# Moving the `routed` supergroup stores of the first layer's routing loop from the sync queue to the scalar engine's queue

A Trainium2 kernel in raw Bass, reviewed for correctness before it was run.

## The reference

~~~python
import numpy as np
import jax
import jax.numpy as jnp
def _softmax(x, axis=-1):
    return jax.nn.softmax(x, axis=axis)
def _gelu(x):
    return jax.nn.gelu(x, approximate=True)
def _silu(x):
    return jax.nn.silu(x)
def _sigmoid(x):
    return jax.nn.sigmoid(x)
def _layernorm(x, axis=-1, eps=1e-05):
    m = jnp.mean(x, axis=axis, keepdims=True)
    v = jnp.var(x, axis=axis, keepdims=True)
    return (x - m) / jnp.sqrt(v + eps)
def _scatter_add(tgt, idx, src, axis=0):
    return tgt.at[idx].add(src)
def _segment_sum(src, seg, n):
    return jax.ops.segment_sum(src, seg, n)
kernel_name = 'mk_gnn_resnorm_d2_gnn_r32_f36421'
def setup_inputs(seed: int=0):
    np.random.seed(seed)
    _w = jnp.asarray
    def _rec_inputs():
        import jax
        import jax.numpy as jnp
        _gk = jax.random.key(seed)
        x = 0.0002542 + 0.9999 * jax.random.normal(jax.random.fold_in(_gk, 1), (6250, 64), jnp.float32)
        src = jax.random.randint(jax.random.fold_in(_gk, 2), (100000,), 0, 6250, jnp.int32)
        dst = jax.random.randint(jax.random.fold_in(_gk, 3), (100000,), 0, 6250, jnp.int32)
        _o = jnp.argsort(dst, stable=True)
        src = src[_o]
        dst = dst[_o]
        edge_attr_32 = 0.000189758 + 1.00013 * jax.random.normal(jax.random.fold_in(_gk, 11), (100000, 32), jnp.float32)
        edge_type_2 = jax.random.randint(jax.random.fold_in(_gk, 13), (100000,), 0, 2, jnp.int32)
        return (x, src, dst, edge_attr_32, edge_type_2)
    x, src, dst, edge_attr_32, edge_type_2 = _rec_inputs()
    def _L0_gnn_setup():
        import jax, jax.numpy as jnp
        import numpy as np
        N_ENTITIES = 6250
        N_RELATIONS = 2
        EMBED_DIM = 64
        N_EDGES = 62500
        key = jax.random.key(seed)
        k1, k2, k3, k4, k5, k6, k7, k8 = jax.random.split(key, 8)
        edge_index = jax.random.randint(k1, (2, N_EDGES), 0, N_ENTITIES, dtype=jnp.int32)
        edge_type = jax.random.randint(k2, (N_EDGES,), 0, N_RELATIONS, dtype=jnp.int32)
        entity_emb = jax.random.normal(k3, (N_ENTITIES, EMBED_DIM), dtype=jnp.float32)
        relation_emb = jax.random.normal(k4, (N_RELATIONS, EMBED_DIM), dtype=jnp.float32)
        att_w = jax.random.normal(k5, (2 * EMBED_DIM, 1), dtype=jnp.float32) * 0.08
        att_b = jax.random.normal(k6, (1,), dtype=jnp.float32) * 0.08
        W_w = jax.random.normal(k7, (EMBED_DIM, EMBED_DIM), dtype=jnp.float32) * 0.12
        W_b = jax.random.normal(k8, (EMBED_DIM,), dtype=jnp.float32) * 0.12
        return {'edge_index': edge_index, 'edge_type': edge_type, 'entity_emb': entity_emb, 'relation_emb': relation_emb, 'att_w': att_w, 'att_b': att_b, 'W_w': W_w, 'W_b': W_b}
    _L0_gnn_all = _L0_gnn_setup()
    _L0_gnn_in = {k: v for k, v in _L0_gnn_all.items() if k in ('relation_emb', 'att_w', 'att_b', 'W_w', 'W_b')}
    del _L0_gnn_all
    def _L1_gnn_setup():
        import jax, jax.numpy as jnp
        import numpy as np
        N_NODES = 3125
        N_EDGES = 50000
        HID = 64
        EDIM = 32
        def _linear_params(key, fan_in, fan_out):
            kw, kb = jax.random.split(key)
            bound = 1.0 / np.sqrt(fan_in)
            w = jax.random.uniform(kw, (fan_in, fan_out), jnp.float32, -bound, bound)
            b = jax.random.uniform(kb, (fan_out,), jnp.float32, -bound, bound)
            return (w, b)
        key = jax.random.key(seed)
        ks = jax.random.split(key, 7)
        x = jax.random.normal(ks[0], (N_NODES, HID), jnp.float32)
        edge_index = jax.random.randint(ks[1], (2, N_EDGES), 0, N_NODES, jnp.int64)
        edge_attr = jax.random.normal(ks[2], (N_EDGES, EDIM), jnp.float32)
        ew1, eb1 = _linear_params(ks[3], 2 * HID + EDIM, HID)
        ew2, eb2 = _linear_params(ks[4], HID, HID)
        nw1, nb1 = _linear_params(ks[5], 2 * HID, HID)
        nw2, nb2 = _linear_params(ks[6], HID, HID)
        return {'x': x, 'edge_index': edge_index, 'edge_attr': edge_attr, 'ew1': ew1, 'eb1': eb1, 'ew2': ew2, 'eb2': eb2, 'nw1': nw1, 'nb1': nb1, 'nw2': nw2, 'nb2': nb2}
    _L1_gnn_all = _L1_gnn_setup()
    _L1_gnn_in = {k: v for k, v in _L1_gnn_all.items() if k in ('ew1', 'eb1', 'ew2', 'eb2', 'nw1', 'nb1', 'nw2', 'nb2')}
    del _L1_gnn_all
    return {'x': x, 'src': src, 'dst': dst, 'edge_attr_32': edge_attr_32, 'edge_type_2': edge_type_2, 'L0_gnn_relation_emb': _L0_gnn_in['relation_emb'], 'L0_gnn_att_w': _L0_gnn_in['att_w'], 'L0_gnn_att_b': _L0_gnn_in['att_b'], 'L0_gnn_W_w': _L0_gnn_in['W_w'], 'L0_gnn_W_b': _L0_gnn_in['W_b'], 'L1_gnn_ew1': _L1_gnn_in['ew1'], 'L1_gnn_eb1': _L1_gnn_in['eb1'], 'L1_gnn_ew2': _L1_gnn_in['ew2'], 'L1_gnn_eb2': _L1_gnn_in['eb2'], 'L1_gnn_nw1': _L1_gnn_in['nw1'], 'L1_gnn_nb1': _L1_gnn_in['nb1'], 'L1_gnn_nw2': _L1_gnn_in['nw2'], 'L1_gnn_nb2': _L1_gnn_in['nb2']}
def reference(x, src, dst, edge_attr_32, edge_type_2, L0_gnn_relation_emb, L0_gnn_att_w, L0_gnn_att_b, L0_gnn_W_w, L0_gnn_W_b, L1_gnn_ew1, L1_gnn_eb1, L1_gnn_ew2, L1_gnn_eb2, L1_gnn_nw1, L1_gnn_nb1, L1_gnn_nw2, L1_gnn_nb2):
    import jax
    import jax.numpy as jnp
    def _L0_gnn_ref(edge_index, edge_type, entity_emb, relation_emb, att_w, att_b, W_w, W_b):
        import jax, jax.numpy as jnp
        import numpy as np
        N_ENTITIES = 6250
        N_RELATIONS = 2
        EMBED_DIM = 64
        N_EDGES = 62500
        head = entity_emb[edge_index[0]]
        tail = entity_emb[edge_index[1]]
        rel = relation_emb[edge_type]
        head_rel = jnp.concatenate([head, rel], axis=-1)
        att_scores = jax.nn.sigmoid(head_rel @ att_w + att_b)
        neighbor_emb = att_scores * tail
        aggr_emb = jax.ops.segment_sum(neighbor_emb, edge_index[0], num_segments=N_ENTITIES)
        return jnp.tanh(aggr_emb @ W_w.T + W_b)
    def _L1_gnn_ref(x, edge_index, edge_attr, ew1, eb1, ew2, eb2, nw1, nb1, nw2, nb2):
        import jax, jax.numpy as jnp
        import numpy as np
        N_NODES = 3125
        N_EDGES = 50000
        HID = 64
        EDIM = 32
        def _linear_params(key, fan_in, fan_out):
            kw, kb = jax.random.split(key)
            bound = 1.0 / np.sqrt(fan_in)
            w = jax.random.uniform(kw, (fan_in, fan_out), jnp.float32, -bound, bound)
            b = jax.random.uniform(kb, (fan_out,), jnp.float32, -bound, bound)
            return (w, b)
        row, col = (edge_index[0], edge_index[1])
        edge_features = jnp.concatenate([x[row], x[col], edge_attr], axis=-1)
        h = jax.nn.relu(edge_features @ ew1 + eb1)
        messages = h @ ew2 + eb2
        aggregated = jax.ops.segment_sum(messages, row, num_segments=x.shape[0])
        out = jnp.concatenate([x, aggregated], axis=-1)
        out = jax.nn.relu(out @ nw1 + nb1)
        out = out @ nw2 + nb2
        return out
    edge_index = jnp.stack([src, dst])
    x = _layernorm(x + _L0_gnn_ref(edge_index, edge_type_2, x, L0_gnn_relation_emb, L0_gnn_att_w, L0_gnn_att_b, L0_gnn_W_w, L0_gnn_W_b), axis=-1)
    x = _layernorm(x + _L1_gnn_ref(x, edge_index, edge_attr_32, L1_gnn_ew1, L1_gnn_eb1, L1_gnn_ew2, L1_gnn_eb2, L1_gnn_nw1, L1_gnn_nb1, L1_gnn_nw2, L1_gnn_nb2), axis=-1)
    return x
_drawn_inputs = setup_inputs
def setup_inputs(seed=0):
    import zlib
    import numpy as np
    out = dict(_drawn_inputs(seed))
    spreads = {}
    factors = {'L1_gnn_nb1': 2.764}
    for name, (base, spread) in spreads.items():
        noise = np.random.default_rng([zlib.crc32(name.encode()), seed]).standard_normal(out[name].shape)
        drawn = base * np.exp(spread * noise) if base else spread * noise
        out[name] = jnp.asarray(drawn.astype(out[name].dtype))
    for name, factor in factors.items():
        out[name] = (out[name] * factor).astype(out[name].dtype)
    return out
~~~

## The kernel before

This version passed the check below.

Parts that the change does not touch are left out, as marked.

~~~python
import concourse.bass as bass
from concourse import mybir
from contextlib import ExitStack
f32 = mybir.dt.float32
i32 = mybir.dt.int32
bf16 = mybir.dt.bfloat16
f16 = mybir.dt.float16
ALU = mybir.AluOpType
ACT = mybir.ActivationFunctionType
AX = mybir.AxisListType
N = 6250
E = 100000
D = 64
A = 32
P = 128
HI = -(-N // P)
TG = 16
GE = TG * P
EG = -(-E // GE)
EJ = EG * TG
TAIL = (E - (EG - 1) * GE) // TG
NB = HI + 1
B2 = 7 * NB // 10
ST = 832
SG = ST // TG
SS = ST + TG
FULL = E // P
META = 3
R = D + A + META
KEY, DST, TYP = range(D + A, R)
TT = 7
C7 = 7
NC = HI // C7
W = D + 1
SLOTS = TG
HALF = SLOTS * D
AHEAD = 4
HOT_POOL = 4
L1B = 7
RANK_STEPS = 8
EPS = 1e-05
G_MEMSETS = 17
# ... lines 43 to 45 left out
KE = 3
QG = 4
GR = KE * P
NSG = -(-E // (QG * GR))
NG = -(-E // GR)
GP = NSG * QG
SGE = QG * GR
LAST = E - (NSG - 1) * SGE
S = 4
SC = S * P
BG = 8
NT = GP // BG
CAP = 672
CAP_LAST = 640
LEAST = 544
LEAST_LAST = 448
ROWS = (HI - 1) * CAP + CAP_LAST
TILES = ROWS // P
SPARE = 8 * P
XW = 3 * D + 2
RW = S * XW
AR = 3 * A + 3
HW = 3 * D + 1
HS = 196
NW = 32
LAG_X = 12
RB = 8
TB = 5
QUADS = (HI - 1) // QG
TILES_F = HI * TB
assert TILES == TILES_F + QUADS and CAP == TB * P + P // QG and CAP_LAST == TB * P
assert GP == NT * BG and TILES * P == ROWS and NG * GR >= E and NG > GP - QG and LAG_X % QG == 0
PIECES = []
for b in range(HI):
# ... lines 80 to 82 left out
LAST_PIECE = [max(k for k, p in enumerate(PIECES) if p[0] == b) for b in range(HI)]
REM_PIECE = [k for k, p in enumerate(PIECES) if p[1] == TB]
XST_LANDED = [16 * (1 + c // 3 + (1 if c == NC - 1 else 0)) for c in range(NC)]
NODES_CHUNK = C7 * P
PER_GROUP = N * GR / E
AHEAD_NODES = 96
LEAD = 14
SG_BOUND = [0] + [int((NODES_CHUNK * (c + 1) - AHEAD_NODES) / PER_GROUP) // QG for c in range(NC - 1)] + [NSG]
STEPS = C7 * (NC - 1) + LEAD + C7
KEYS_STEP = HI + C7 - 1
assert KEYS_STEP + NC < STEPS
SG_AT = [[] for _ in range(STEPS + 1)]
# ... lines 95 to 97 left out
GROUPS_AT = [[j for sg in sgs for j in range(sg * QG, min(sg * QG + QG, NG))] for sgs in SG_AT]
# ... lines 99 to 103 left out
def general_path(nc, psum, sem, sems, x, src, dst, attr, etype, rel, att_w, att_b, WT, W_b,
                 ew1, eb1, ew2, eb2, nw1, nb1, nw2, nb2, out):
    sorted_rec = nc.dram_tensor("sorted_rec", (P * SS, R), f32, kind="Internal").ap()
    q_table = nc.dram_tensor("q_table", (HI * P, D), f32, kind="Internal").ap()
    tile_dram = nc.dram_tensor("tile_dram", (2, TT * P), i32, kind="Internal").ap()
# ... lines 109 to 111 left out
    with ctx:
        def sb(name, shape, dt=f32):
            return ctx.enter_context(nc.sbuf_tensor("g_" + name, shape, dt))
# ... lines 115 to 205 left out
        CW = C7 * P
# ... lines 207 to 516 left out
        def sync(sp):
# ... lines 518 to 589 left out
            for c in range(NC):
                sp.wait_ge(f_ready, c + 1)
                rows = min(C7 * P, N - c * C7 * P)
                full = rows // P
                o = out[c * C7 * P:c * C7 * P + full * P, :].rearrange("(h p) d -> p h d", p=P)
# ... lines 595 to 844 left out
        def tensor(pe):
# ... lines 846 to 983 left out
            H = CW // 2
# ... lines 985 to 1010 left out
def bass_gnn_two_layers(nc, x, src, dst, attr, etype, rel, att_w, att_b, WT, W_b,
                        ew1, eb1, ew2, eb2, nw1, nb1, nw2, nb2, out):
    ctx = ExitStack()
    with ctx:
        pool_of = {}
        def sem(name):
            return ctx.enter_context(nc.semaphore(name))
# ... lines 1018 to 1028 left out
        psum = ctx.enter_context(nc.psum_tensor("psum", [P, 8, 512], f32))
        general = general_path(nc, psum, general_sem, general_sems, x, src, dst, attr, etype, rel, att_w, att_b, WT, W_b,
                               ew1, eb1, ew2, eb2, nw1, nb1, nw2, nb2, out)
        rec0 = nc.dram_tensor("rec0", (ROWS + SPARE, RW), bf16, kind="Internal").ap()
        rec1 = nc.dram_tensor("rec1", (ROWS + SPARE, S * D), f32, kind="Internal").ap()
        routed = nc.dram_tensor("routed", (NSG, AR, QG, SC), bf16, kind="Internal").ap()
        base_d = nc.dram_tensor("base_d", (NB * GP,), f16, kind="Internal").ap()
        keyT = nc.dram_tensor("keyT", (9 * P, P), bf16, kind="Internal").ap()
        x_parts = nc.dram_tensor("x_parts", (HI * P, 3, D), bf16, kind="Internal").ap()
        q_parts = nc.dram_tensor("q_parts", (HI * P, 3, D), bf16, kind="Internal").ap()
        def sb(name, shape, dt=f32, to=ctx):
            return to.enter_context(nc.sbuf_tensor(name, shape, dt))
# ... lines 1041 to 1077 left out
        H = sb("H", [P, HI, KE, GP], f16, first)
# ... lines 1079 to 1094 left out
        M = [sb(f"M{s}", [P, 2 * KE, SC], bf16, first) for s in range(3)]
        xwin = [sb(f"xwin{s}", [P, QG, 3 * D], bf16, first) for s in range(3)]
        B = [sb(f"B{s}", [P, SC], bf16, first) for s in range(3)]
        U = [sb(f"U{s}", [P, QG, SC], bf16, first) for s in range(4)]
# ... lines 1099 to 1185 left out
        CW = C7 * P
# ... lines 1187 to 1237 left out
        at_done = fast_sem("at_done")
        at_copied = fast_sem("at_copied")
        at_stored = fast_sems("at_stored", 2)
        dst_b_in = fast_sems("dst_b_in", 2)
        b_ready = fast_sem("b_ready")
# ... lines 1243 to 1316 left out
        at = {}
        n_scattered = [16 * len(range(s, NG, RB)) for s in range(RB)]
        attr_count = [[16 * (1 + sg // 3) for sg in range(NSG)], 16 * (1 + (NSG - 1) // 3) + 16]
        chunks = [slice(c * C7, (c + 1) * C7) for c in range(NC)]
        WEIGHTS = 18
# ... lines 1322 to 1335 left out
        C_IDENT_B, C_IDENT, C_SMALL, C_ALL = 2, 5, 17, 26
        def fast_vector(dve):
# ... lines 1338 to 1394 left out
            def node_matrices(sg):
                dve.wait_ge(dst_b_in[sg % 2], 16 * (sg // 2 + 1))
                real = min(QG, NG - sg * QG)
                dve.tensor_scalar(B[sg % 3][0:real * NW, :], B[sg % 3][0:real * NW, :], part_32[0:real * NW, 0:1], None, ALU.is_equal).then_inc(b_ready, 1)
            for k in range(2):
                split_attr(0, k)
# ... lines 1401 to 1404 left out
            route_matrices(0)
            for i in range(NG + LAG_X):
                t, r, sg, q = i // BG + 1, i % BG, i // QG, i % QG
                if t < NT and 1 <= r <= 6:
# ... lines 1409 to 1411 left out
                if q == 3 and i + 1 >= LAG_X and sg + 1 - LAG_X // QG < NSG:
                    node_matrices(sg + 1 - LAG_X // QG)
                if i % 2 == 1 and i + 1 < NG:
                    route_matrices((i + 1) // 2)
            dve.wait_ge(prod_ready, NT)
# ... lines 1417 to 1497 left out
            def node_one_hot(sg):
                dve.wait_ge(dst1_in[sg % 4], 16 * (sg // 4 + 1))
                real = min(QG, NG - sg * QG)
                dve.tensor_scalar(U1[sg % 4][3 * A:P, 0:real, :], U1[sg % 4][3 * A:P, 0:real, :], part_32[3 * A:P, 0:1], None, ALU.is_equal).then_inc(b1_ready, 1)
            for s in range(STEPS):
                if s + 1 < HI:
# ... lines 1504 to 1561 left out
                    if PIECES[i][0] + 1 < HI:
                        transposed_hot(PIECES[i][0] + 1)
                    hot_of(PIECES[i][0])
                if 0 <= i - 1 < len(PIECES):
                    add_rows(i - 1)
                if 0 <= i - 3 < len(PIECES) and PIECES[i - 3][1] == 0:
                    split_rest(i - 3)
                for b in range(HI):
                    if LAST_PIECE[b] == i - 5:
                        sums1_of(b)
            def add_nodes(c):
                dve.wait_ge(f_hid, c + 1)
                if c >= 2:
                    dve.wait_ge(f_out, c - 1)
                dve.tensor_tensor(hidT[c % 2][0:D, :].rearrange("p (b n) -> p b n", b=2), psum[0:D, 4:6, 0:CW // 2],
                                  x1T[0:D, c * CW:(c + 1) * CW].rearrange("p (b n) -> p b n", b=2), ALU.add).then_inc(f_sum, 1)
            m = [0]
            def fstep(ins):
                m[0] += 1
                ins.then_inc(f_step, 1)
                dve.wait_ge(f_step, m[0])
            add_nodes(0)
            for c in range(NC + 1):
                if c + 1 < NC:
                    add_nodes(c + 1)
                if c < NC:
                    rows = th[0][:, :, :]
                    dve.wait_ge(f_out, c + 1)
                    fstep(dve.tensor_tensor(rows, psum[:, 6 + c % 2, 0:C7 * D].rearrange("p (h d) -> p h d", d=D), x1[:, chunks[c], 0:D], ALU.add))
                    at["out", c] = m[0]
                    centre(fstep, rows, xs[:, chunks[c], :], c % 2)
                    at["var1", c] = m[0]
                if c >= 1:
                    dve.wait_ge(f_rstd, c)
                    scale(xs[:, chunks[c - 1], :], (c - 1) % 2).then_inc(f_ready, 1)
        def fast_gpsimd(pool):
            for s in range(3):
                pool.wait_ge(xst_done[s], 16 * len(range(s, NC, 3)))
            for s in range(3):
                pool.memset(xwin[s][:, :, :], 0.0).then_inc(win_set, 1)
            pool.wait_ge(zeroed0, 48)
            for j in range(NG):
                pool.wait_ge(rec_ready, j + 1)
                pool.wait_ge(dest_ready, j // BG + 1)
                pool.indirect_dma_start(out=rec0, out_offset=bass.IndirectOffsetOnAxis(ap=dest[:, j:j + 1], axis=0),
                                        in_=rec[j % RB][:, :], in_offset=None).then_inc(scattered[j % RB], 16)
            for s in range(RB):
                pool.wait_ge(scattered[s], n_scattered[s])
            pool.memset(x1[:, :, D:W], 1.0).then_inc(late_set, 1)
            pool.memset(acc1[:, :, D:W], 1.0).then_inc(late_set, 1)
            pool.wait_ge(zeroed1, 16 * HI)
            def power_of(k):
                pool.wait_ge(n_step, at["var", k])
                if k >= 2:
                    pool.wait_ge(n_x1, k - 1)
                pool.tensor_tensor(rstd[k % 2][:, :], var[k % 2][:, :], power[:, :], ALU.pow).then_inc(n_rstd, 1)
            for s in range(STEPS):
                for i, j in enumerate(GROUPS_AT[s]):
                    pool.wait_ge(row1_ready, j + 1)
                    pool.indirect_dma_start(out=rec1, out_offset=bass.IndirectOffsetOnAxis(ap=dest[:, j:j + 1], axis=0),
                                            in_=row1[j % RB][:, :], in_offset=None).then_inc(scattered[j % RB], 16)
                    if i == 1 and in_stage(s, 2) is not None:
                        power_of(in_stage(s, 2))
                if not GROUPS_AT[s] and in_stage(s, 2) is not None:
                    power_of(in_stage(s, 2))
            for s in range(RB):
                pool.wait_ge(scattered[s], 2 * n_scattered[s])
            pool.wait_ge(k_stored, 32)
            for s in range(5):
                pool.memset(hbuf[s][:, :, :, 3 * D:HW], 1.0).then_inc(ones_set, 1)
            for s in range(2):
                pool.memset(hrem[s][:, :, :, 3 * D:HW], 1.0).then_inc(ones_set, 1)
            def rest(k):
                h, hu = h_of(k)
                pool.wait_ge(h_ready, k + 1)
                pool.tensor_tensor(h[:, :, :, D:2 * D], h[:, :, :, 0:D], hu[:, :, :, 0:D], ALU.subtract).then_inc(h_rest, 1)
            rest(0)
            for k in range(len(PIECES)):
                if k + 1 < len(PIECES):
                    rest(k + 1)
                if PIECES[k][1] != 0:
                    h, hu = h_of(k)
                    pool.wait_ge(h_rest, k + 1)
                    pool.tensor_tensor(h[:, :, :, 2 * D:3 * D], h[:, :, :, D:2 * D], hu[:, :, :, D:2 * D], ALU.subtract).then_inc(h_split, 1)
            for c in range(NC):
                pool.wait_ge(f_step, at["var1", c])
                if c >= 2:
                    pool.wait_ge(f_ready, c - 1)
                pool.tensor_tensor(rstd[c % 2][:, :], var[c % 2][:, :], power[:, :], ALU.pow).then_inc(f_rstd, 1)
        def fast_sync(sp, load_attr, zero_rows, zero_last):
            first_rows = [sp.alloc_register(f"first_row{q}") for q in range(QG)]
            def load_windows(table, rows, done, sg):
                sp.load(first_rows, win_row[0:1, sg, :])
                for q in range(min(QG, NG - sg * QG)):
                    row = sp.snap(first_rows[q], min_val=0, max_val=N - NW)
                    rows(q, table[bass.ds(row, NW), :, :]).then_inc(done, 16)
            def load_x_windows(sg):
                def window(q, parts):
                    return sp.dma_start(xwin[sg % 3][q * NW:(q + 1) * NW, q, :], parts.rearrange("r a d -> r (a d)"))
                load_windows(x_parts, window, xwin_in[sg % 3], sg)
            sp.wait_ge(cols_T, 3)
            sp.wait_ge(base_out, 16)
            sp.dma_start(base_row[:, :, :].rearrange("o b g -> o (b g)"), base_d.unsqueeze(0)).then_inc(base_in, 16)
            for s in range(3):
                sp.wait_ge(xst_done[s], 16 * len(range(s, NC, 3)))
            sp.wait_ge(win_set, 3)
            for i in range(NG + LAG_X):
                sg, q = i // QG, i % QG
                if q == 0 and sg + 3 < NSG:
                    sp.wait_ge(attr_rest, sg + 1)
                    sp.wait_ge(keys_in, sg + 1)
                    load_attr(sg + 3)
                if q == 1 and 1 <= sg <= NSG:
                    k = sg - 1
                    real = min(QG, NG - k * QG)
                    sp.wait_ge(at_stored[k % 2], 16 * (k // 2 + 1))
                    if k >= 3:
                        sp.wait_ge(x_done, 4 * k - 8)
                    if k >= 2:
                        sp.wait_ge(b_ready, k - 1)
                    sp.dma_start(B[k % 3][0:real * NW, :],
                                 routed[k, AR - 1, 0:real, :].unsqueeze(1).to_broadcast([real, NW, SC])).then_inc(dst_b_in[k % 2], 16)
                    load_x_windows(k)
                if q == 2 and sg < HI - 1:
                    zero_rows(rec1, zero_rec[:, :].bitcast(f32), S * D, sg, sg + 1, zeroed1)
                if q == QG - 1 and sg < NSG:
                    real = min(QG, NG - sg * QG)
                    sp.wait_ge(at_copied, sg * QG + real)
                    sp.dma_start(routed[sg, :, 0:real, :], U[sg % 4][0:AR, 0:real, :]).then_inc(at_stored[sg % 2], 16)
            zero_last(rec1, zero_rec[:, :].bitcast(f32), S * D, zeroed1)
            last = (HI - 1) * P
            sp.wait_ge(xs_zero, 1)
            sp.dma_start(xs[:, 0:HI - 1, :], x[0:last, :].rearrange("(h p) d -> p h d", p=P)).then_inc(xs_in, 16)
            sp.dma_start(xs[0:N - last, HI - 1, :], x[last:N, :]).then_inc(xs_in, 16)
            for s in range(RB):
                sp.wait_ge(scattered[s], n_scattered[s])
            def load_bucket(b):
                if b >= 3:
                    sp.wait_ge(v_done, b - 2)
                sp.dma_start(rbuf[b % 3][:, :, :], rec0[b * CAP:b * CAP + TB * P, :].rearrange("(t p) w -> p t w", p=P)).then_inc(r_in[b % 3], 16)
                if b % QG == 0 and b < HI - 1:
                    k = b // QG
                    if k >= 2:
                        sp.wait_ge(v_done, b - QG)
                    for c in range(QG):
                        lo = (b + c) * CAP + TB * P
                        sp.dma_start(rrem[k % 2][c * NW:(c + 1) * NW, 0, :], rec0[lo:lo + NW, :]).then_inc(rr_in[k % 2], 16)
            def load_q_windows(sg):
                def window(q, parts):
                    return sp.dma_start(qwin[sg % 4][3 * A:P, q, :, :], parts)
                load_windows(q_parts, window, routes_in[sg % 4], sg)
            def load_routes(sg):
                real = min(QG, NG - sg * QG)
                if sg >= 4:
                    sp.wait_ge(t1_done, 4 * sg - 12)
                sp.dma_start(U1[sg % 4][3 * A:P, 0:real, :], routed[sg, AR - 1:AR, 0:real, :].to_broadcast([NW, real, SC])).then_inc(dst1_in[sg % 4], 16)
                sp.dma_start(U1[sg % 4][0:3 * A, 0:real, :], routed[sg, 0:3 * A, 0:real, :]).then_inc(routes_in[sg % 4], 16)
                sp.wait_ge(q_stored, 16 * (chunk_of(sg) + 1))
                load_q_windows(sg)
            def store_q(k):
                sp.wait_ge(n_split, 2 * k + 2)
                sp.dma_start(q_parts[k * C7 * P:(k + 1) * C7 * P].rearrange("(h p) a d -> p h a d", p=P), q_out[k % 2][:, :, :, :]).then_inc(q_stored, 16)
            load_bucket(0)
            load_bucket(1)
            for s in range(STEPS):
                if in_stage(s, 6) is not None:
                    store_q(in_stage(s, 6))
                if s == KEYS_STEP + 1:
                    sp.wait_ge(k_copied, 2)
                    sp.dma_start(keyT[0:8 * P, :].rearrange("(n p) c -> p n c", p=P), key_rows[:, 0:8, :]).then_inc(k_stored, 16)
                    sp.dma_start(keyT[8 * P:TILES * S, :], key_rows[0:TILES * S - 8 * P, 8, :]).then_inc(k_stored, 16)
                if s + 1 == LEAD:
                    sp.wait_ge(qwin_set, 4)
                for sg in SG_AT[s + 1]:
                    load_routes(sg)
                if s + 2 < HI:
                    load_bucket(s + 2)
            for s in range(RB):
                sp.wait_ge(scattered[s], 2 * n_scattered[s])
            sp.wait_ge(k_stored, 32)
            for b in range(HI):
                if b >= 2:
                    sp.wait_ge(hT_ready, b - 1)
                sp.dma_start(merged(keyb[b % 2][:, :, :]), keyT[b * TB * S:(b + 1) * TB * S, :].rearrange("r c -> (r c)").unsqueeze(0).to_broadcast([P, TB * SC])).then_inc(keyb_in[b % 2], 16)
                if b % QG == 0 and b < HI - 1:
                    k = b // QG
                    if k >= 1:
                        sp.wait_ge(hTr_ready, k)
                    lo = (TILES_F + k) * S
                    sp.dma_start(merged(keybr[:, :, :]), keyT[lo:lo + S, :].rearrange("r c -> (r c)").unsqueeze(0).to_broadcast([P, SC])).then_inc(keybr_in, 16)
                if b >= 3:
                    sp.wait_ge(z_added, LAST_PIECE[b - 3] + 1)
                sp.dma_start(r1buf[b % 3][:, :, :], rec1[b * CAP:b * CAP + TB * P, :].rearrange("(t p) w -> p t w", p=P)).then_inc(r1_in[b % 3], 16)
                if b % QG == 0 and b < HI - 1:
                    if k >= 2:
                        sp.wait_ge(z_added, REM_PIECE[k - 2] + 1)
                    for c in range(QG):
                        lo = (b + c) * CAP + TB * P
                        sp.dma_start(r1rem[k % 2][c * NW:(c + 1) * NW, 0, :], rec1[lo:lo + NW, :]).then_inc(r1r_in[k % 2], 16)
            for c in range(NC):
                sp.wait_ge(f_ready, c + 1)
                rows = min(C7 * P, N - c * C7 * P)
                full = rows // P
                o = out[c * C7 * P:c * C7 * P + full * P, :].rearrange("(h p) d -> p h d", p=P)
                sp.dma_start(o, xs[:, c * C7:c * C7 + full, :]).then_inc(stored, 16)
                if rows % P:
                    sp.dma_start(out[N - rows % P:N, :], xs[0:rows % P, HI - 1, :]).then_inc(stored, 16)
            sp.wait_ge(stored, 16 * (NC + 1))
        def fast_scalar(act):
            act.wait_ge(cols_copied, 3)
            act.wait_ge(consts, C_ALL)
            act.wait_ge(p_step, at["prelude"])
            def copy_prior(t):
                act.wait_ge(prior_done, t + 1)
                if t >= 2:
                    act.wait_ge(prod_ready, t - 1)
                act.activation(merged(prior[t % 2][:, :, :]), psum[:, 6, 0:HI * BG], ACT.Copy).then_inc(prior_copied, 1)
            def copy_keys(sg):
                act.wait_ge(attr_in[sg % 3], attr_landed(sg))
                if sg >= 3:
                    act.wait_ge(at_done, 4 * sg - 8)
                act.activation(abuf[sg % 3][:, :, :, 0:A], stage_u[sg % 3].rearrange("p q (k c) -> p q k c", k=KE), ACT.Copy)
                act.activation(abuf[sg % 3][:, :, :, 3 * A:AR], e_cols[:, sg * QG:(sg + 1) * QG, :, :], ACT.Copy)
            def copy_rest(sg):
                act.wait_ge(attr_rest, sg + 1)
                act.activation(abuf[sg % 3][:, :, :, A:2 * A], rest_u[sg % 2].rearrange("p q (k c) -> p q k c", k=KE), ACT.Copy).then_inc(keys_in, 1)
            copy_keys(0)
            copy_rest(0)
            copy_prior(0)
            for i in range(NG + LAG_X):
                t, r, sg, q = i // BG + 1, i % BG, i // QG, i % QG
                if t < NT and r == 0:
                    copy_prior(t)
                if q == 1 and sg + 1 < NSG:
                    copy_keys(sg + 1)
                if q == 2 and sg + 1 < NSG:
                    copy_rest(sg + 1)
                if i < NG:
                    act.wait_ge(at_done, i + 1)
                    if sg >= 4:
                        act.wait_ge(x_done, 4 * sg - 12)
                    if sg == 0 and q == 0:
                        for s in range(3):
                            act.wait_ge(xst_done[s], 16 * len(range(s, NC, 3)))
                    act.activation(U[sg % 4][:, q, :], psum[:, i % 2, :], ACT.Copy).then_inc(at_copied, 1)
                if i >= LAG_X:
                    j = i - LAG_X
                    act.wait_ge(x_done, j + 1)
                    if j >= RB:
                        act.wait_ge(scattered[j % RB], 16 * (j // RB))
                    act.activation(rec[j % RB][:, :].rearrange("p (b n) -> p b n", b=2), psum[:, 2 + 2 * (j % 2):4 + 2 * (j % 2), 0:2 * XW], ACT.Copy).then_inc(rec_ready, 1)
            def pair_keys(pairs, nt, t):
                act.activation(pairs.rearrange("p t (j y) two -> p (t j) y two", y=2),
                               slot_keys(t).unsqueeze(3).to_broadcast([P, nt * S, 2, 2]), ACT.Copy).then_inc(keyp_ready, 1)
            def pair_bucket(b):
                act.wait_ge(r_in[b % 3], 16 * (b // 3 + 1))
                if b >= 3:
                    act.wait_ge(keyc_ready, b - 2 + (b - 3 + QG) // QG)
                pair_keys(keyp[b % 3][:, :, :, :], TB, rbuf[b % 3])
                if b % QG == 0 and b < HI - 1:
                    k = b // QG
                    act.wait_ge(rr_in[k % 2], 64 * (k // 2 + 1))
                    pair_keys(keypr[k % 2][:, :, :, :], 1, rrem[k % 2])
            def weigh(b):
                act.wait_ge(v_done, b + 1)
                if b >= 2:
                    act.wait_ge(agg_ready, b - 1)
                for r in range(2):
                    act.activation(weighed[b % 2][:, r, :], psum[:, b % 2, r * 3 * D:(r + 1) * 3 * D], ACT.Copy,
                                   scale=att[:, r, b:b + 1]).then_inc(weighed_ready, 1)
            def copy_sums(k):
                act.wait_ge(n_T1, k + 1)
                if k >= 2:
                    act.wait_ge(n_lin, k - 1)
                act.activation(nT[k % 2][:, :], pair(4)[0:W], ACT.Copy).then_inc(n_T1c, 1)
            def tanh_of(k):
                act.wait_ge(n_lin, k + 1)
                if k >= 2:
                    act.wait_ge(n_step, at["var", k - 2])
                act.activation(th[k % 2][:, :, :], psum[:, 6, 0:C7 * D].rearrange("p (h d) -> p h d", d=D), ACT.Tanh).then_inc(n_th, 1)
            def copy_x1(k):
                act.wait_ge(n_T2, k + 1)
                act.activation(x1T[:, k * CW:(k + 1) * CW], pair(4)[0:W], ACT.Copy).then_inc(n_T2c, 1)
            def round_first(k):
                act.wait_ge(n_pq, k + 1)
                if k >= 2:
                    act.wait_ge(q_stored, 16 * (k - 1))
                for y, table in enumerate((ptab[:, chunks[k], 0, :], q_out[k % 2][:, :, 0, :])):
                    act.activation(table, pair(6).rearrange("p (h w) -> p h w", w=2 * D)[:, :, y * D:(y + 1) * D], ACT.Copy).then_inc(n_hi, 1)
            def round_second(k):
                for y, table in enumerate((ptab[:, chunks[k], 1, :], q_out[k % 2][:, :, 1, :])):
                    act.wait_ge(n_rest, 2 * k + y + 1)
                    act.activation(table, pq_rest[k % 2][:, :, y * D:(y + 1) * D], ACT.Copy).then_inc(n_mid, 1)
            def node_work(s):
                for phase, work in ((0, copy_sums), (1, tanh_of), (3, copy_x1), (4, round_first), (5, round_second)):
                    if in_stage(s, phase) is not None:
                        work(in_stage(s, phase))
                if s == KEYS_STEP:
                    act.wait_ge(k_T, 2)
                    act.activation(merged(key_rows[:, 0:8, :]), psum[:, 4, :].bitcast(bf16), ACT.Copy).then_inc(k_copied, 1)
                    act.activation(key_rows[0:TILES * S - 8 * P, 8, :], psum[0:TILES * S - 8 * P, 5, :].bitcast(bf16)[:, 0:P], ACT.Copy).then_inc(k_copied, 1)
                    act.wait_ge(w_step, 1)
                    act.activation(ew2T[:, :], psum[0:D, 0, 0:W], ACT.Copy).then_inc(w_copied, 1)
                if KEYS_STEP < s <= KEYS_STEP + NC:
                    c = s - KEYS_STEP - 1
                    if c == 0:
                        act.wait_ge(w_step, 2)
                        act.activation(M65[:, :], psum[0:W, 1, 0:D], ACT.Copy).then_inc(w_copied, 1)
                    act.wait_ge(x_lin, c + 1)
                    act.activation(x1T[0:D, c * CW:(c + 1) * CW].rearrange("p (b n) -> p b n", b=2),
                                   psum[0:D, 4 + 2 * (c % 2):6 + 2 * (c % 2), 0:CW // 2], ACT.Copy).then_inc(x_linc, 1)
            act.wait_ge(a_step, at["att"])
            for r in range(2):
                act.activation(att[:, r, :], xw[:, :], ACT.Sigmoid, bias=relw[:, r:r + 1]).then_inc(att_ready, 1)
            act.wait_ge(att_ready, 2)
            pair_bucket(0)
            pair_bucket(1)
            for s in range(STEPS):
                if 0 <= s - 1 < HI:
                    weigh(s - 1)
                for i, j in enumerate(GROUPS_AT[s]):
                    if i == 2:
                        node_work(s)
                    act.wait_ge(t1_done, j + 1)
                    if j >= RB:
                        act.wait_ge(scattered[j % RB], n_scattered[j % RB] + 16 * (j // RB))
                    act.activation(row1[j % RB][:, :], psum[:, 2 + j % 2, 0:S * D], ACT.Copy).then_inc(row1_ready, 1)
                if len(GROUPS_AT[s]) <= 2:
                    node_work(s)
                if s + 2 < HI:
                    pair_bucket(s + 2)
            for i in range(len(PIECES) + 5):
                if i < len(PIECES):
                    b, t0, n = PIECES[i]
                    act.wait_ge(z_added, i + 1)
                    if t0 == TB:
                        if b >= 2 * QG:
                            act.wait_ge(s1_done, LAST_PIECE[b - QG - 1] + 1)
                    elif h_index[i] >= 5:
                        act.wait_ge(s1_done, h_piece[h_index[i] - 5] + 1)
                    act.activation(h_of(i)[0][:, :, :, 0:D], zs[i % 3][:, 0:n, :].rearrange("p t (j d) -> p t j d", d=D), ACT.Relu).then_inc(h_ready, 1)
                for b in range(HI):
                    if LAST_PIECE[b] == i - 5:
                        act.wait_ge(acc_ready, b + 1)
                        act.activation(acc1[:, b, D:W], psum[:, 6 + b % 2, 3 * D:HW], ACT.Copy).then_inc(cnt_ready, 1)
            act.wait_ge(s1_done, len(PIECES))
            for s in range(2):
                act.activation(hidT[s][D:W, :], x1T[D:W, 0:CW], ACT.Copy).then_inc(ones_set, 1)
            for c in range(NC + 1):
                if c < NC:
                    act.wait_ge(f_T, c + 1)
                    if c >= 2:
                        act.wait_ge(f_hid, c - 1)
                    act.activation(nT[c % 2][:, :], pair(0)[0:W], ACT.Copy).then_inc(f_Tc, 1)
                if c >= 1:
                    k = c - 1
                    act.wait_ge(f_sum, k + 1)
                    act.activation(hidT[k % 2][0:D, :], hidT[k % 2][0:D, :], ACT.Relu).then_inc(f_hidc, 1)
        def fast_tensor(pe):
            pe.wait_ge(consts, C_ALL)
            def prior_sums(t):
                g = slice(t * BG, (t + 1) * BG)
                if t:
                    pe.wait_ge(prior_copied, t)
                for k in range(KE):
                    pe.matmul(psum[:, 6, 0:HI * BG], lower_h[:, :], H[:, :, k, g], start=(k == 0), stop=False)
                pe.matmul(psum[:, 6, 0:HI * BG], ones_h[0:1, :], base_row[0:1, 0:HI, g], start=False, stop=True).then_inc(prior_done, 1)
            def jumps(t):
                pe.wait_ge(cmp_ready, t + 1)
                if t:
                    pe.wait_ge(dest_ready, t)
                for g in range(BG):
                    ins = pe.matmul(psum[:, 7, g:g + 1], cmp[t % 2][:, g, :], delta_h[:, t * BG + g:t * BG + g + 1], start=True, stop=True)
                ins.then_inc(jump_done, 1)
            def route(i):
                s = i // QG % 3
                pe.wait_ge(attr_split, i // QG + 1)
                pe.wait_ge(keys_in, i // QG + 1)
                pe.wait_ge(m_ready, i // 2 + 1)
                if i >= 2:
                    pe.wait_ge(at_copied, i - 1)
                for k in range(KE):
                    ins = pe.matmul(psum[:, i % 2, :], abuf[s][:, i % QG, k, :], M[i // 2 % 3][:, i % 2 * KE + k, :],
                                    start=(k == 0), stop=(k == KE - 1))
                ins.then_inc(at_done, 1)
            def rows(j):
                sg, q = j // QG, j % QG
                pe.wait_ge(b_ready, sg + 1)
                pe.wait_ge(xwin_in[sg % 3], 16 * QG * (sg // 3) + 16 * min(QG, NG - sg * QG))
                if j >= 2:
                    pe.wait_ge(rec_ready, j - 1)
# ... lines 1953 to 1960 left out
            jumps(0)
            for i in range(NG + LAG_X):
                t, r = i // BG + 1, i % BG
                if t < NT and r == 0:
                    prior_sums(t)
                if t < NT and r == 6:
                    jumps(t)
                if i < NG:
                    route(i)
                if i >= LAG_X:
# ... lines 1971 to 1991 left out
            def route_nodes(j):
                sg, q = j // QG, j % QG
                if q == 0:
                    pe.wait_ge(routes_in[sg % 4], 16 * (1 + QG) * (sg // 4) + 16 * (1 + min(QG, NG - sg * QG)))
                    pe.wait_ge(b1_ready, sg + 1)
                if j >= 2:
# ... lines 1998 to 2033 left out
            def transpose_keys():
# ... lines 2035 to 2037 left out
                for n in range(9):
                    m = min(P, TILES * S - n * P)
                    out_T = psum[:, 4 + n // 8, :].bitcast(bf16)
                    ins = pe.transpose(out_T[0:m, n % 8 * P:(n % 8 + 1) * P], singles[:, n * P:n * P + m, 0], ident_b[:, :])
# ... lines 2042 to 2155 left out
        def _(dve):
# ... lines 2157 to 2196 left out
            dve.wait_ge(dst_cast, 1)
            step(dve.tensor_reduce(d_lim[:, 0, :], by_group, AX.X, ALU.min))
            step(dve.tensor_reduce(d_lim[:, 1, :], by_group, AX.X, ALU.max))
            settle()
            step(dve.tensor_scalar(d_lim[:, 2, :], d_lim[:, 0, :], float(N - NW), None, ALU.min))
            at["window"] = n[0]
            dve.wait_ge(counted, 1)
# ... lines 2204 to 2253 left out
        def _(sp):
# ... lines 2255 to 2281 left out
            def load_nodes(c):
                t, done, lo = xst[c % 3], xst_in[c % 3], c * C7 * P
                full = min(C7, (N - lo) // P)
                sp.dma_start(t[:, 0:full, 0, :], x[lo:lo + full * P, :].rearrange("(h p) d -> p h d", p=P)).then_inc(done, 16)
                if full < C7:
# ... lines 2287 to 2459 left out
_INS = ["x", "src", "dst", "edge_attr_32", "edge_type_2", "L0_gnn_relation_emb", "L0_gnn_att_w", "L0_gnn_att_b",
        "L0_gnn_W_wT", "L0_gnn_W_b", "L1_gnn_ew1", "L1_gnn_eb1", "L1_gnn_ew2", "L1_gnn_eb2", "L1_gnn_nw1",
        "L1_gnn_nb1", "L1_gnn_nw2", "L1_gnn_nb2"]
def kernel(**inputs):
# ... lines 2464 to 2469 left out
    for name in _INS:
        a = np.ascontiguousarray(inputs[name])
        arrays[f"in_{name}"] = a
        args.append(nc.dram_tensor(f"in_{name}", a.shape, mybir.dt.from_np(a.dtype), kind="ExternalInput").ap())
    out = nc.dram_tensor("out_nodes", (N, D), f32, kind="ExternalOutput").ap()
# ... lines 2475 to 2478 left out
~~~

## The change

The change takes the DRAM store of each supergroup's routed block, `U[sg % 4]` to `routed[sg]`, off the sync engine and issues it from the scalar engine, which has just copied that block out of PSUM. The store goes out as soon as the last group of the supergroup is copied, so the sync queue no longer stops on `at_copied` between its attribute and window loads. The sync engine still waits on `at_stored` before it reads `routed` back to broadcast the destination row into `B`.

~~~diff
--- before.py
+++ after.py
@@ -1683,12 +1683,8 @@
                                  routed[k, AR - 1, 0:real, :].unsqueeze(1).to_broadcast([real, NW, SC])).then_inc(dst_b_in[k % 2], 16)
                     load_x_windows(k)
                 if q == 2 and sg < HI - 1:
                     zero_rows(rec1, zero_rec[:, :].bitcast(f32), S * D, sg, sg + 1, zeroed1)
-                if q == QG - 1 and sg < NSG:
-                    real = min(QG, NG - sg * QG)
-                    sp.wait_ge(at_copied, sg * QG + real)
-                    sp.dma_start(routed[sg, :, 0:real, :], U[sg % 4][0:AR, 0:real, :]).then_inc(at_stored[sg % 2], 16)
             zero_last(rec1, zero_rec[:, :].bitcast(f32), S * D, zeroed1)
             last = (HI - 1) * P
             sp.wait_ge(xs_zero, 1)
             sp.dma_start(xs[:, 0:HI - 1, :], x[0:last, :].rearrange("(h p) d -> p h d", p=P)).then_inc(xs_in, 16)
@@ -1809,8 +1805,11 @@
                     act.wait_ge(x_done, j + 1)
                     if j >= RB:
                         act.wait_ge(scattered[j % RB], 16 * (j // RB))
                     act.activation(rec[j % RB][:, :].rearrange("p (b n) -> p b n", b=2), psum[:, 2 + 2 * (j % 2):4 + 2 * (j % 2), 0:2 * XW], ACT.Copy).then_inc(rec_ready, 1)
+                if sg < NSG and i == min(sg * QG + QG, NG) - 1:
+                    act.wait_ge(at_copied, i + 1)
+                    act.dma_start(routed[sg, :, 0:q + 1, :], U[sg % 4][0:AR, 0:q + 1, :]).then_inc(at_stored[sg % 2], 16)
             def pair_keys(pairs, nt, t):
                 act.activation(pairs.rearrange("p t (j y) two -> p (t j) y two", y=2),
                                slot_keys(t).unsqueeze(3).to_broadcast([P, nt * S, 2, 2]), ACT.Copy).then_inc(keyp_ready, 1)
             def pair_bucket(b):
~~~

## The check

The check is the build for the chip, then a run in the instruction-level simulator with its race detector on. The run must end, and the outputs must be finite and agree with the reference within bounds. The ways it can end:

A. it passes
B. a data race: two accesses to the same memory (SBUF, PSUM or DRAM) that nothing orders, a PSUM bank conflict among them
C. a semaphore race: a wait that different increments can meet, or an increment or clear that is not ordered with a wait and can change what the wait sees
D. deadlock or hang: instructions wait on each other for ever, whether the build finds the cycle, the simulator stops, or the run times out
E. NaN or inf turns up in an output or on the way
F. wrong values: finite, but they differ from the reference by more than the check allows
G. a read of memory that was never written or still holds another tile's data, or an access out of bounds
H. the build refuses the kernel: no space, an operand or instruction that the hardware rules do not allow, or a check of the builder such as low-precision accumulation
I. the chip stops the program with an error

## The review, before the run

Sizes: NG = 261, NSG = 66, QG = 4, LAG_X = 12. The loops on both engines make 273 trips.

**Which stores are issued.** The condition `i == min(sg * QG + QG, NG) - 1` fires at i = 3, 7, ..., 259 and at i = 260 for sg = 65. There q = 0, so `0:q + 1` equals the old `real` = 1. Each supergroup is stored once with the old shape, and bf16 goes to bf16 without a cast. `at_stored[0]` and `at_stored[1]` each get 33 increments of 16. The last wait, k = 65 at sync trip 265, asks for 528 = 33 * 16. Totals are safe.

**U, written then stored.** The scalar engine writes `U[sg % 4]`, then runs `act.wait_ge(at_copied, i + 1)`. `at_copied` counts one per group, so all copies have landed before the DMA. Safe.

**U reuse.** Supergroup sg + 4 waits for `x_done` of 4*sg + 4. That needs `b_ready`, then `dst_b_in`, then the sync engine's wait on store sg. The chain is closed only if that `at_stored` wait means what it says.

**Deadlock.** Store k at scalar trip 4k+3 needs `x_done` only through group 4k-9, and attribute loads that sync issued long before. Sync waits for store k at trip 4k+5. No cycle.

**Build rules.** A plain copy from the scalar queue is a legal HWDGE DMA, and every name used is in scope. Numerics are unchanged.

**`at_stored`, two semaphores by parity.** This place deserves the least trust. Stores k and k+2 both increment `at_stored[k % 2]`, and sync runs `sp.wait_ge(at_stored[k % 2], 16 * (k // 2 + 1))` at its trip 4k+5. Before the change, sync itself issued store k+2 at trip 4k+11, behind that wait in its own program order. Store k had therefore landed before k+2 existed.

Now the scalar engine issues store k+2 at its trip 4k+11, so something must make that engine wait until sync has passed wait k or store k has landed. The main candidates are:

- `act.wait_ge(x_done, j + 1)` with j = 4k-1 covers supergroup k-1 only. It proves wait k-1, while wait k is proved by j = 4k, one trip after the store is issued.
- The U reuse wait, `x_done` of 4(k+2)-12 = 4k-4, is weaker.
- `at_done` of 4k+12 needs `m_ready` 2k+6, which the vector engine gives at its trip 4k+9. `node_matrices(k)`, the consumer of wait k, comes at its trip 4k+11.
- `copy_keys(k+3)` needs the attribute load that sync issues at trip 4k, before trip 4k+5.
- `scattered` and `copy_prior` look back further still.

Concretely, k = 0: the scalar engine can reach i = 11 and issue store 2 on `at_stored[0]` with no `x_done` wait yet executed. Sync may still be in its wait for 16 from store 0. Increments from both stores can make up that 16.

Both stores sit on one queue, but that does not order their completions. The Trainium skill's DMA page (DMA: Bandwidth & Descriptors) says completion is not FIFO per issuing engine, and that two DMAs in flight on one semaphore can satisfy a wait before the first has landed.

The neighbouring code guards exactly this. `if k >= 2: sp.wait_ge(b_ready, k - 1)` protects the two `dst_b_in` semaphores, although `B` has three slots and needs no such wait for its data. The moved store has no counterpart, such as three semaphores or a wait on `b_ready`.

If the wait passed early, the broadcast into `B` could read `routed[k]` before it is written. With usual timing store 0 should land well before trip 11, so values would probably be right. The objection is to the missing order, which a race detector checks.

Chances: A 0.14, B 0.08, C 0.73, D 0.02, E 0.005, F 0.01, G 0.005, H 0.01, I 0.00.

Forecast: C

## The result

The version failed with a semaphore race.

~~~text
SemaphoreRace: Activation (I-14277) increments semaphore 163:pre_added from 16 to 32 and is not ordered after SP (I-4704)'s wait for it >= 16, which can be met by Activation (I-14243) (incremented it to 16) and also by this update: on hardware the wait may pass after either.
~~~

## The repair

A later version passed the same check. Against the failing version:

~~~diff
--- before.py
+++ after.py
@@ -1231,19 +1231,19 @@
         dest_ready = fast_sem("dest_ready")
         attr_in = sems("attr_in", 3)
         attr_rest = fast_sem("attr_rest")
         attr_split = fast_sem("attr_split")
         keys_in = fast_sem("keys_in")
         xwin_in = fast_sems("xwin_in", 3)
         m_ready = fast_sem("m_ready")
         at_done = fast_sem("at_done")
         at_copied = fast_sem("at_copied")
-        at_stored = fast_sems("at_stored", 2)
+        at_stored = fast_sems("at_stored", 4)
         dst_b_in = fast_sems("dst_b_in", 2)
         b_ready = fast_sem("b_ready")
         x_done = fast_sem("x_done")
         rec_ready = fast_sem("rec_ready")
         scattered = fast_sems("scattered", RB)
         xs_in = fast_sem("xs_in")
         xs_zero = fast_sem("xs_zero")
         a_step = fast_sem("a_step")
         att_ready = fast_sem("att_ready")
@@ -1668,19 +1668,19 @@
             for i in range(NG + LAG_X):
                 sg, q = i // QG, i % QG
                 if q == 0 and sg + 3 < NSG:
                     sp.wait_ge(attr_rest, sg + 1)
                     sp.wait_ge(keys_in, sg + 1)
                     load_attr(sg + 3)
                 if q == 1 and 1 <= sg <= NSG:
                     k = sg - 1
                     real = min(QG, NG - k * QG)
-                    sp.wait_ge(at_stored[k % 2], 16 * (k // 2 + 1))
+                    sp.wait_ge(at_stored[k % 4], 16 * (k // 4 + 1))
                     if k >= 3:
                         sp.wait_ge(x_done, 4 * k - 8)
                     if k >= 2:
                         sp.wait_ge(b_ready, k - 1)
                     sp.dma_start(B[k % 3][0:real * NW, :],
                                  routed[k, AR - 1, 0:real, :].unsqueeze(1).to_broadcast([real, NW, SC])).then_inc(dst_b_in[k % 2], 16)
                     load_x_windows(k)
                 if q == 2 and sg < HI - 1:
                     zero_rows(rec1, zero_rec[:, :].bitcast(f32), S * D, sg, sg + 1, zeroed1)
@@ -1802,19 +1802,19 @@
                     act.activation(U[sg % 4][:, q, :], psum[:, i % 2, :], ACT.Copy).then_inc(at_copied, 1)
                 if i >= LAG_X:
                     j = i - LAG_X
                     act.wait_ge(x_done, j + 1)
                     if j >= RB:
                         act.wait_ge(scattered[j % RB], 16 * (j // RB))
                     act.activation(rec[j % RB][:, :].rearrange("p (b n) -> p b n", b=2), psum[:, 2 + 2 * (j % 2):4 + 2 * (j % 2), 0:2 * XW], ACT.Copy).then_inc(rec_ready, 1)
                 if sg < NSG and i == min(sg * QG + QG, NG) - 1:
                     act.wait_ge(at_copied, i + 1)
-                    act.dma_start(routed[sg, :, 0:q + 1, :], U[sg % 4][0:AR, 0:q + 1, :]).then_inc(at_stored[sg % 2], 16)
+                    act.dma_start(routed[sg, :, 0:q + 1, :], U[sg % 4][0:AR, 0:q + 1, :]).then_inc(at_stored[sg % 4], 16)
             def pair_keys(pairs, nt, t):
                 act.activation(pairs.rearrange("p t (j y) two -> p (t j) y two", y=2),
                                slot_keys(t).unsqueeze(3).to_broadcast([P, nt * S, 2, 2]), ACT.Copy).then_inc(keyp_ready, 1)
             def pair_bucket(b):
                 act.wait_ge(r_in[b % 3], 16 * (b // 3 + 1))
                 if b >= 3:
                     act.wait_ge(keyc_ready, b - 2 + (b - 3 + QG) // QG)
                 pair_keys(keyp[b % 3][:, :, :, :], TB, rbuf[b % 3])
                 if b % QG == 0 and b < HI - 1:
~~~

## Which parts matter

Each of these was run through the same check:

- only the part of the repair at lines 1240 to 1240 (from `at_stored = fast_sems("at_stored", 2)`) of the failing version: failed with a semaphore race, as before
- only the part of the repair at lines 1677 to 1677 (from `sp.wait_ge(at_stored[k % 2], 16 * (k // 2 + 1))`) of the failing version: was refused by the build ("IndexError: list index out of range /   line 2474, in kernel: bass_gnn_two_layers(nc, *args, out) /   line 2252, in bass_gnn_two_layers: @block.sync")
- only the part of the repair at lines 1811 to 1811 (from `act.dma_start(routed[sg, :, 0:q + 1, :], U[sg % 4][0:AR, 0:q + 1, :]).`) of the failing version: was refused by the build ("IndexError: list index out of range /   line 2474, in kernel: bass_gnn_two_layers(nc, *args, out) /   line 2383, in bass_gnn_two_layers: @block.scalar")
- the repair without its part at lines 1240 to 1240 (from `at_stored = fast_sems("at_stored", 2)`) of the failing version: was refused by the build ("IndexError: list index out of range /   line 2474, in kernel: bass_gnn_two_layers(nc, *args, out) /   line 2252, in bass_gnn_two_layers: @block.sync")
- the repair without its part at lines 1677 to 1677 (from `sp.wait_ge(at_stored[k % 2], 16 * (k // 2 + 1))`) of the failing version: deadlocked ("DeadlockException: Deadlock detected! / simulate(): machine quiescent with 6 timeline(s) still parked — deadlock: /   core 0 I-10161: parked on SemWait { wait: SyncWait { sync_type: semaphore, id: 155, ant_name: Some("rows1_in1_1"), wait_mode: sem_ge_imm, wait_value: Some(17), wait_reg: None }, receive_overhead_ns: 8 }")
- the repair without its part at lines 1811 to 1811 (from `act.dma_start(routed[sg, :, 0:q + 1, :], U[sg % 4][0:AR, 0:q + 1, :]).`) of the failing version: failed with a semaphore race, as before

## Why

**The fault.** The change moves the store of `U[sg % 4]` to `routed[sg]` from the sync engine to the scalar engine. It keeps two semaphores: the store increments `at_stored[sg % 2]`, and sync waits with `sp.wait_ge(at_stored[k % 2], 16 * (k // 2 + 1))`. Stores k and k+2 therefore share a semaphore. As the scalar engine does not wait for store k to land, the check therefore asks that the increment of store k+2 be ordered after sync's wait for store k.

Before the change, sync's program order gave this. Its wait k stood at its trip i = 4k+5, and sync itself issued store k+2 at its trip 4k+11. Now the scalar engine issues store k+2 at its own trip 4k+11 (the short store 65 at trip 260, with the same outcome), and nothing it has waited for by then proves that sync passed wait k.

- `act.wait_ge(x_done, j + 1)` has j = 4k-1 there. That proves supergroup k-1 only, and for k = 0 it has not yet been executed.
- The wait before U is used again asks for `x_done` of 4(k+2)-12 = 4k-4, which is weaker.
- The proof of wait k runs from the `B` load to `dst_b_in`, `node_matrices(k)`, `b_ready` and `x_done` of 4k+1. The scalar engine meets it at trip 4k+12, one trip too late.

**The message.** One Activation instruction raises the semaphore to 16, another raises it from 16 to 32, and SP's wait asks for 16. That is the first wait on one of the two semaphores: k = 0 against store 2, or k = 1 against store 3. The instruction numbers point to the first pair: 14277 - 14243 = 34, and counting every printed wait, activation and DMA of the scalar engine as one instruction, store 2 comes 34 instructions after store 0, while store 3 comes 43 after store 1. That semaphore 163 is an `at_stored` semaphore is inferred: the moved store is the only scalar DMA in the printed fast path, and changing `at_stored` removes the error.

**The repair.** With four semaphores, the next store on the semaphore of store k is store k+4, at scalar trip 4k+19. There j = 4k+7, so `x_done` >= 4k+8 has been met and wait k is behind. The short last supergroup holds too: store 65 at trip 260 follows `x_done` >= 249, which lies in supergroup 62, while only wait 61 must have passed. This adds the missing order for this wait by reusing existing waits, so it is a cure and not a silenced check.

All three parts are needed, as the runs show.

- Declaring four while still indexing by `% 2` uses only two of them, and the race stays.
- Indexing by `% 4` with two declared gives an IndexError, whether in the wait, the store or both.
- Four declared, wait `% 4`, store `% 2`: the semaphore race remains. Stores 0 and 2 still share `at_stored[0]`.
- Four declared, store `% 4`, wait `% 2`: deadlock. Sync's wait for k = 4, at its trip 21, asks `at_stored[0]` >= 48. Stores 0, 4, 8, 12 and so on raise it, so it cannot reach 48 before store 8, which stands at scalar trip 35. Before that, at scalar trip 28, the scalar engine must pass `x_done` >= 17, which needs the `B` load of supergroup 4. Sync issues that load just after the wait that it is stuck in.

The one parked wait that the deadlock text prints cannot be tied to a line or trip from what is shown.

By the same count three semaphores would suffice for this wait: store k+3 comes at trip 4k+15, after `x_done` >= 4k+4, and the short store 65 at trip 260, after `x_done` >= 249, which just proves wait 62. Not run.

## On a chip

It could do harm. The Trainium skill's page "DMA: Bandwidth & Descriptors" reports, as observed on trn2 in one test program, that a wait on a semaphore shared by two DMAs in flight can pass before the first has landed, and here sync would then broadcast a stale row of `routed[k]` into `B`. Store k would have to be still landing some eight scalar trips later, so it may seldom show; no chip run is shown.

## The review in hindsight

The review named the cause and chose the right letter. The deciding step was to ask which wait stops the scalar engine at trip 4k+11 from issuing store k+2 before sync has passed wait k, and to work out each candidate with numbers: "It proves wait k-1, while wait k is proved by j = 4k, one trip after the store is issued."

It did not stop at the totals, although 33 increments of 16 matched the last wait of 528. It also refused to let the shared queue stand in for completion order, and it used the neighbouring `sp.wait_ge(b_ready, k - 1)` as a sign of what was missing.

Its k = 0 example is the pair that the distance between the message's instruction numbers fits. Of its two suggested cures, three semaphores holds by the count above; neither that nor the wait on `b_ready` was run. No real flaw stands out.

## What to carry to other kernels

When a DMA moves to another engine's queue, find the waits on its completion semaphore and ask what program order used to keep the next increment behind them. For a semaphore shared by every n-th transfer, count out the trip at which transfer k+n is issued, and name a wait the issuer has already passed that proves wait k is over or transfer k has landed. Matching totals do not show this, and a common queue does not order completions. If the number of semaphores changes, the declaration, the increment and the wait must change together: the partial repairs here raced, deadlocked or failed to build.
